# A change to a kernel

A Trainium2 kernel in raw Bass. Each change is traced through the code before it is run; then its result is given, and at the end why.

## The inputs

From the reference program:

~~~python
kernel_name = 'mk_gnn_resnorm_d2_gnn_r64_2a4d6d'
~~~

The reference program's inputs, by name, type and shape:

~~~text
x: float32 [512, 512]
src: int32 [16384]
dst: int32 [16384]
edge_attr_8: float32 [16384, 8]
edge_type_2: int32 [16384]
L0_gnn_Wq: float32 [512, 512]
L0_gnn_bq: float32 [512]
L0_gnn_Wk: float32 [512, 512]
L0_gnn_bk: float32 [512]
L0_gnn_Wv: float32 [512, 512]
L0_gnn_bv: float32 [512]
L0_gnn_Wo: float32 [512, 512]
L0_gnn_bo: float32 [512]
L0_gnn_ln1_g: float32 [512]
L0_gnn_ln1_b: float32 [512]
L0_gnn_ln2_g: float32 [512]
L0_gnn_ln2_b: float32 [512]
L0_gnn_W1: float32 [512, 1024]
L0_gnn_b1: float32 [1024]
L0_gnn_W2: float32 [1024, 512]
L0_gnn_b2: float32 [512]
L1_gnn_basis1: float32 [30, 512, 512]
L1_gnn_att1: float32 [2, 30]
L1_gnn_gate_w1: float32 [2, 512, 1]
L1_gnn_root1: float32 [512, 512]
L1_gnn_bias1: float32 [512]
L1_gnn_basis2: float32 [30, 512, 512]
L1_gnn_att2: float32 [2, 30]
L1_gnn_gate_w2: float32 [2, 512, 1]
L1_gnn_root2: float32 [512, 512]
L1_gnn_bias2: float32 [512]
~~~

## The kernel

This version passes the check below. Parts that the changes do not touch are left out, as marked.

~~~python
from contextlib import ExitStack
import concourse.bass as bass
from concourse import mybir
F32, BF16, F16 = mybir.dt.float32, mybir.dt.bfloat16, mybir.dt.float16
I32, U32 = mybir.dt.int32, mybir.dt.uint32
ALU = mybir.AluOpType
ACT = mybir.ActivationFunctionType
AX = mybir.AxisListType.X
RMAX = bass.bass_isa.ReduceOp.max
P = 128
N = 512
C = 512
# ... lines 13 to 20 stand in the diff
EC = EDGES // P
# ... lines 22 to 32 stand in the diff
RHS_W = UW * BIN
GROUPS = 4
BP = GROUPS * BASES
TILE_ROWS = 4
TILES = C // GROUPS // TILE_ROWS
RING = 4
NO_EDGE = 2.0 ** 100
# ... lines 40 to 46 stand in the diff
    return start, end - step + 1, step
def build(nc, x, src, dst, etype, attr, cols, rows, wq, wk, wv, wo, w1, w2, basis, att, gates, roots, out):
    edge_rows = nc.dram_tensor("edge_rows", (NS * P, FIELDS), F32).ap()
    w_rows = nc.dram_tensor("w_rows", (2, TYPES * GROUPS, P, C), F32).ap()
    ctx = ExitStack()
    with ctx:
        def sb(name, shape, dt=F32):
            return ctx.enter_context(nc.sbuf_tensor(name, shape, dt))
        def sem(name):
            return ctx.enter_context(nc.semaphore(name))
        dense = sb("dense", [P, NC * NM * N])
        mats = dense[:, :].rearrange("p (c a r) -> p c a r", c=NC, a=NM)
        qk = sb("qk", [P, 2 * H * N])
        q_t = qk[:, 0:H * N].rearrange("p (h n) -> p h n", h=H)
        k_t, heads_t = (qk[:, a * N:(a + NC) * N].rearrange("p (c n) -> p c n", c=NC) for a in (H, H + NC))
        v1 = sb("v1", [P, NC, H // 2, 3, D])
        x0 = sb("x0", [P, NC, C])
        ring = sb("ring", [P, RING, TILE_ROWS * C])
        wrows = sb("wrows", [P, 2, 2, C])
        pool_mem = sb("pool_mem", [P, 7200])
# ... lines 67 to 80 stand in the diff
        colv = sb("colv", [P, 4 * 6 + 8])
        bq_scaled = sb("bq_scaled", [P, NC])
        stats = sb("stats", [P, NC, 6])
        mv = sb("mv", [P, NC, 2])
        rstd = sb("rstd", [P, NC])
# ... lines 86 to 92 stand in the diff
            for s in shape:
                n *= s
            size = n * (2 if dt in (BF16, F16) else 4) // 4
            v = base[:, start:start + size]
            v = v if dt == F32 else v.bitcast(dt)
            if len(shape) == 2:
                v = v.rearrange("p (a b) -> p a b", a=shape[0])
# ... lines 100 to 111 stand in the diff
        attr_sb, at = carve(pool_mem, at, [EC, H])
# ... lines 113 to 143 stand in the diff
        none_t, none = probs, ring[:, 3, :].rearrange("p (c n) -> p c n", c=NC)
        row4 = wrows[:, :, :, :].rearrange("p a b n -> p (a b) n")
        wo_sb = ring[:, 0, :].rearrange("p (c n) -> p c n", c=NC)
        w1_sb = ring[:, 1:3, :].rearrange("p a n -> p (a n)").rearrange("p (c n) -> p c n", c=NC)
        w2_sb, root_a, w_a = mats[:, :, 0:2], mats[:, :, 2], mats[:, :, 3:5]
        w_b, root_b = mats[:, :, 5:7], mats[:, :, 7]
        z2, z2_t, x1 = q_t[:, 0:4], q_t[:, 4:8], k_t
        h1_t = exps[:, :, :, :].rearrange("p a c n -> p (a c) n")
        msgs, (junk, at) = exps, carve(pool_mem, H * N, [2, N])
# ... lines 153 to 177 stand in the diff
        score_mm, max_ready, exp_done = sem("score_mm"), sem("max_ready"), sem("exp_done")
        exp_mm, prob_done, value_mm, head_done = (sem(n) for n in (
            "exp_mm", "prob_done", "value_mm", "head_done"))
        late_in, wo_in, w1_in, w2_in = sem("late_in"), sem("wo_in"), sem("w1_in"), sem("w2_in")
        wa_in, wb_in = sem("wa_in"), sem("wb_in")
        x1_mm, gates_in = sem("x1_mm"), sem("gates_in")
        z2_ready, z2_mm, z2_ev = sem("z2_ready"), sem("z2_mm"), sem("z2_ev")
        h1_mm, h1_ev, x2_mm = sem("h1_mm"), sem("h1_ev"), sem("x2_mm")
        y_ready, y_mm, y_ev = sem("y_ready"), sem("y_mm"), sem("y_ev")
        gate_ready, gate_ev = sem("gate_ready"), sem("gate_ev")
# ... lines 188 to 198 stand in the diff
            for layer in range(2):
                rows_of = basis[layer].rearrange("b (g i) o -> (b g) (i o)", g=GROUPS)
                to = w_rows[layer].rearrange("g (m j) o -> g m j o", j=TILE_ROWS)
                def load_tiles(m):
                    for k in range(RING):
                        sp.wait_ge(basis_mm, m + (layer * TILES + k + 1))
                        sp.dma_start(ring[0:BP, k, :], rows_of[:, bass.ds((m + k) * (TILE_ROWS * C), TILE_ROWS * C)])\
                          .then_inc(basis_in[k], 16)
                def store_rows(m):
                    for half in range(2):
                        sp.wait_ge(basis_ev, m + (layer * TILES + 2 * half + 2 + EV0))
                        for j in range(TILE_ROWS):
                            sp.dma_start(to[:, bass.ds(m + 2 * half, 2), j, :],
                                         wrows[32 * j:32 * j + TYPES * GROUPS, half, :, :]).then_inc(w_out[half], 16)
# ... lines 213 to 226 left out
            for layer, (w_to, root_to, w_done) in enumerate(((w_a, root_a, wa_in), (w_b, root_b, wb_in))):
                sp.wait_ge(prob_done, (5, 8)[layer] * NC)
                for c in range(NC):
                    sp.dma_start(w_to[:, c], w_rows[layer].rearrange("(t c) p n -> p c t n", t=TYPES)[:, c]).then_inc(w_done, 16)
                sp.dma_start(root_to, roots[layer].rearrange("(c p) n -> p c n", p=P)).then_inc(w_done, 16)
            sp.wait_ge(head_done, H)
            sp.dma_start(gate_rows, gates.unsqueeze(0).to_broadcast([P, 2 * TYPES, C])).then_inc(gates_in, 16)
            for c in range(NC):
                sp.wait_ge(out_ready, c + 1)
                sp.dma_start(out[c * P:(c + 1) * P, :], g1_out[:, c, :]).then_inc(out_done, 16)
            sp.wait_ge(out_done, 16 * NC)
        @block.gpsimd
        def _(pool):
            pool.iota(iota_bin[:, :], [[1, NBIN]], base=0, channel_multiplier=0,
# ... lines 241 to 247 stand in the diff
                               pattern=[[-1, P]], channel_multiplier=1).then_inc(consts, 1)
# ... lines 249 to 271 stand in the diff
                pool.tensor_copy(stage_idx[:, half, :], edge_idx[:, bass.ds(j, 8)]).then_inc(staged, 1)
                pool.tensor_copy(stage_row[:, half, :, :], fields[:, bass.ds(j, 8), :]).then_inc(staged, 1)
                pool.wait_ge(staged, n)
                pool.sem_inc(stage_go, 1)
                for k in range(8):
                    pool.indirect_dma_start(
                        out=edge_rows, out_offset=bass.IndirectOffsetOnAxis(ap=stage_idx[:, half, k:k + 1], axis=0),
# ... lines 279 to 303 stand in the diff
            act.sem_inc(basis_ev, EV0)
            def roots_of_variance(n):
                for c in range(NC):
                    act.wait_ge(var_ready, NC * n + c + 1)
                    act.activation(rstd[:, c:c + 1], rstd[:, c:c + 1], ACT.Sqrt).then_inc(std_ready, 1)
            def basis_rows(half, n, turn):
                if turn is not None:
                    act.wait_ge(w_out[half], turn)
# ... lines 312 to 317 stand in the diff
            for c in range(NC):
                act.activation(z_t[:, c, :], ps[:, c, :], ACT.Identity, scale=colv[:, c:c + 1],
# ... lines 320 to 345 stand in the diff
            for k in range(STEPS):
                h, r = divmod(k, NC)
                act.wait_ge(max_ready, k + 1)
                if h >= 2:
                    act.wait_ge(exp_mm, NC * (h - 1))
                act.activation(exps[:, h % 2, r, :], ps[:, r, :], ACT.Exp, scale=-1.0,
                               bias=neg_max[:, h, r:r + 1]).then_inc(exp_done, 1)
            roots_of_variance(1)
            act.wait_ge(z2_mm, NC)
            for c in range(NC):
                act.activation(z2_t[:, c, :], ps[:, c, :], ACT.Identity, scale=colv[:, 16 + c:17 + c],
                               bias=colv[:, 20 + c:21 + c]).then_inc(z2_ev, 1)
# ... lines 358 to 361 left out
            for layer in range(2):
                to, done, ev = ((y_t, y_mm, y_ev), (g1_t, g1_mm, g1_ev))[layer]
# ... lines 364 to 366 left out
                act.wait_ge(gate_ready, layer + 1)
                act.activation(gate[:, :, :], gate_dot[:, :, :], ACT.Sigmoid).then_inc(gate_ev, 1)
                act.wait_ge(gate_ev, layer + 1)
                for g in range(TYPES * NC):
                    t, c = divmod(g, NC)
                    act.wait_ge(msg_mm, TYPES * NC * layer + g + 1)
                    act.activation(msgs[:, t, c, :], ps[:, 4 + c, :], ACT.Copy,
                                   scale=gate[:, c, t:t + 1]).then_inc(msg_ev, 1)
            roots_of_variance(3)
        @block.vector
        def _(dve):
            count = [0]
            def step(ins):
# ... lines 380 to 386 stand in the diff
            step(dve.tensor_tensor(onehot_bin, bin_f.unsqueeze(1).to_broadcast([P, NBIN, EC]),
                                   iota_bin[:, :].unsqueeze(2).to_broadcast([P, NBIN, EC]), ALU.is_equal))
            flat_oh = onehot_bin.rearrange("p b e -> p (b e)")
# ... lines 390 to 392 left out
            step(dve.memset(bin_base[:, 0:1], 0.0))
            step(dve.tensor_copy(bin_cum[:, 1:NBIN + 1], running[:, :, EC - 1:EC].rearrange("p b e -> p (b e)")))
            dve.tensor_tensor(bin_cnt[:, :], bin_cum[:, 1:NBIN + 1], bin_cum[:, 0:NBIN], ALU.subtract).then_inc(cnt_ready, 1)
# ... lines 396 to 422 stand in the diff
                    step(dve.reciprocal(rstd[:, c:c + 1], rstd[:, c:c + 1]))
                    dve.tensor_scalar(to[:, c, :], v[:, c, :], mv[:, c, 0:1], rstd[:, c:c + 1], ALU.subtract, ALU.mult)\
                       .then_inc(ready, 1)
                for c in range(NC):
                    arrive(c)
                    step(dve.bn_stats(stats[:, c, :], v[:, c, :]))
                    step(dve.bn_aggr(mv[:, c, :], stats[:, c, :]))
                    dve.tensor_scalar(rstd[:, c:c + 1], mv[:, c, 1:2], EPS, None, ALU.add).then_inc(var_ready, 1)
# ... lines 431 to 474 stand in the diff
            dve.sem_inc(slot_added, ADDED0)
# ... lines 476 to 490 stand in the diff
                dve.tensor_scalar(none_t[:, c, :], none_t[:, c, :], 0.0, NO_EDGE, ALU.is_equal, ALU.mult).then_inc(none_ready, 1)
            def largest(k):
                h, r = divmod(k, NC)
                dve.wait_ge(score_mm, k + 1)
                dve.tensor_tensor_reduce(out=ps[:, r, :], in0=ps[:, r, :], in1=none[:, r, :], scale=1.0, scalar=NO_EDGE,
                                         op0=ALU.add, op1=ALU.min, accum_out=neg_max[:, h, r:r + 1]).then_inc(max_ready, 1)
            def prob(k):
                h, c = divmod(k, NC)
                dve.wait_ge(exp_mm, k + 1)
                if h >= 1:
# ... lines 501 to 521 stand in the diff
                    step(dve.tensor_tensor(x0[:, k - STEPS, :], x0[:, k - STEPS, :], row4[:, 0, :], ALU.add))
            def bring_x1(c):
                dve.wait_ge(x1_mm, c + 1)
# ... lines 525 to 534 left out
            def gate_dots(layer, v, c):
                for t in range(TYPES):
                    ins = dve.tensor_tensor_reduce(out=junk[:, t, :], in0=v[:, c, :], in1=gate_rows[:, TYPES * layer + t, :],
                                                   scale=1.0, scalar=0.0, op0=ALU.mult, op1=ALU.add,
# ... lines 539 to 562 left out
        def _(pe):
            mm = nc.tensor.matmul
            def transpose_rows(v, r, bank, ready, done):
                pe.wait_ge(ready, r + 1)
                for c in range(NC):
                    last = nc.tensor.transpose(ps[:, bank + c, r * P:(r + 1) * P], v[:, r, c * P:(c + 1) * P], ident[:, :])
                last.then_inc(done, 1)
            def product(bank, pairs, done=None, start=True, stop=True):
                for i, (l, r) in enumerate(pairs):
                    last = mm(ps[:, bank, :], l, r, start=start and i == 0, stop=stop and i == len(pairs) - 1)
                if done is not None:
                    last.then_inc(done, 1)
            def then_transposes(make, v, bank, ready, done):
                for n in range(NC):
                    make(n)
                    if n >= 1:
                        transpose_rows(v, n - 1, bank, ready, done)
                transpose_rows(v, NC - 1, bank, ready, done)
            def basis_tile(layer, k, n, turn):
# ... lines 582 to 632 stand in the diff
                transpose_rows(none_t, r, 0, none_ready, none_mm)
            pe.wait_ge(basis_ev, 2 * TILES + EV0)
            def scores(k):
# ... lines 636 to 640 left out
                mm(ps[:, r, :], q_t[:, h, r * P:(r + 1) * P], k_t[:, h // 2, :], start=True, stop=True).then_inc(score_mm, 1)
            def transpose_exps(k):
# ... lines 643 to 646 left out
                for r in range(NC):
                    last = nc.tensor.transpose(ps[:, 4 + k % 2, r * P:(r + 1) * P], exps[:, h % 2, r, c * P:(c + 1) * P],
# ... lines 649 to 730 left out
~~~

## The check

Each version is built for the chip and then run in the instruction-level simulator with its race detector on. The run must end, and the outputs must be finite and agree with the reference within bounds. A version can fail by a data race, a semaphore race, a deadlock, NaN or inf, wrong values, a read of memory that it has not written, or a refusal by the build. The simulator fills memory that was never written with NaN and refuses most reads of bytes that still belong to an earlier tile.

## Change 1, to the kernel above

~~~diff
--- before.py
+++ after.py
@@ -13,8 +13,6 @@
 NC = C // P
 H = 8
 D = C // H
-SLOT_TURN = 16
-TILED = 128
 HID = 1024
 NH = HID // P
 EDGES = 16384
@@ -22,11 +20,17 @@
 TYPES = 2
 BASES = 30
 EPS = 1e-5
+QKV_BANKS = (0, 1, 2, 3, 6, 7)
 SCALE = 1.0 / 8.0
 BIN = 16
 NBIN = N // BIN
-NS = 160
-FIELDS = 12
+GROUP = 2 * P
+NS = 192
+PAIRS = NS // 2
+FIELDS = 15
+FIRST_SLOTS = 16
+FIRST = 24
+SLOT_TURN, TILED = 16, 32
 NM = H + TYPES
 UW = 3 * H + TYPES
 HI_W, LO_W = NM * BIN, H * BIN
@@ -40,7 +44,7 @@
 TINY = 1e-37
 STEPS = H * NC
 EXP_LAG, VALUE_LAG = 5, 7
-ADDED0, MM0, TILE0, EV0 = 2, 4, RING, 2
+ADDED0, MM0, TILE0, EV0 = 4, 4, RING, 2
 COLS = ["L0_gnn_ln1_g", "L0_gnn_ln1_b", "L0_gnn_bq", "L0_gnn_bk", "L0_gnn_ln2_g", "L0_gnn_ln2_b", "L0_gnn_b1"]
 ROWS = ["L0_gnn_bv", "L0_gnn_bo", "L0_gnn_b2", "L1_gnn_bias1", "L1_gnn_bias2"]
 def span(start, end, step):
@@ -67,14 +71,13 @@
         stage_idx = sb("stage_idx", [P, 2, 8], U32)
         stage_row = sb("stage_row", [P, 2, 8, FIELDS])
         ident = sb("ident", [P, P])
-        ident_b = sb("ident_b", [P, P], BF16)
         tri = sb("tri", [P, P])
         ones = sb("ones", [P, P])
-        zero_blk = sb("att_blk", [P, 2, 32])
+        att_blk = sb("att_blk", [P, 2, 32])
         iota_node = sb("iota_node", [P, N], F16)
-        iota_bin = sb("iota_bin", [P, NBIN])
-        iota_src = sb("iota_src", [P, BIN])
-        iota_slot = sb("iota_slot", [1, NS])
+        iota_bin = sb("iota_bin", [P, NBIN], F16)
+        iota_src = sb("iota_src", [P, BIN], BF16)
+        iota_pair = sb("iota_pair", [1, PAIRS])
         group_diff = sb("group_diff", [P, TYPES, GROUPS], I32)
         group_mask = sb("group_mask", [P, TYPES, GROUPS])
         att_sb = sb("att_sb", [BP, 2, TYPES])
@@ -86,7 +89,7 @@
         neg_max = sb("neg_max", [P, H, NC])
         gate_dot = sb("gate_dot", [P, NC, TYPES])
         gate = sb("gate", [P, NC, TYPES])
-        slot_off = sb("slot_off", [1, NS], I32)
+        pair_off = sb("pair_off", [1, PAIRS], I32)
         ps = ctx.enter_context(nc.psum_tensor("ps", [P, 8, 512], F32))
         def carve(base, start, shape, dt=F32):
             n = 1
@@ -100,12 +103,24 @@
             elif len(shape) == 3:
                 v = v.rearrange("p (a b c) -> p a b c", a=shape[0], b=shape[1])
             return v, start + size
-        onehot_bin, at = carve(dense, 0, [NBIN, EC])
-        running, at = carve(dense, at, [NBIN, EC])
+        onehot_bin, at = carve(dense, 0, [NBIN, EC], F16)
+        running, at = carve(dense, at, [NBIN, EC], F16)
+        places, at = carve(dense, at, [NBIN, EC])
         wqkv, at = carve(dense, at, [3, NC, C])
         z, at = carve(dense, at, [NC, C])
         z_t, at = carve(dense, at, [NC, N])
-        bv_row = dense[:, at:at + C]
+        bv_row, at = carve(dense, at, [C])
+        weight_f, at = carve(dense, at, [EC, H])
+        bin_cum, at = carve(dense, at, [NBIN + 1])
+        bin_base, at = carve(dense, at, [NBIN + 1])
+        bin_cnt, at = carve(dense, at, [NBIN])
+        bin_pairs_i, at = carve(dense, at, [NBIN], I32)
+        bin_pairs_s, at = carve(dense, at, [NBIN], I32)
+        bin_pairs, at = carve(dense, at, [NBIN])
+        bin_off, at = carve(dense, at, [NBIN])
+        bias_max, at = carve(dense, at, [H])
+        bias_top, at = carve(dense, at, [H])
+        assert at <= NC * NM * N
         src_i, at = carve(pool_mem, 0, [EC], I32)
         dst_i, at = carve(pool_mem, at, [EC], I32)
         typ_i, at = carve(pool_mem, at, [EC], I32)
@@ -113,31 +128,21 @@
         fields, at = carve(pool_mem, at, [EC, FIELDS])
         src_lo, at = carve(pool_mem, at, [EC], I32)
         src_hi, at = carve(pool_mem, at, [EC], I32)
-        bin_f, at = carve(pool_mem, at, [EC])
+        bin_f, at = carve(pool_mem, at, [EC], F16)
         pos, at = carve(pool_mem, at, [EC])
         pos_i, at = carve(pool_mem, at, [EC], I32)
         pos_lo, at = carve(pool_mem, at, [EC], I32)
         pos_hi, at = carve(pool_mem, at, [EC], I32)
         edge_idx, at = carve(pool_mem, at, [EC], U32)
-        filler = pool_mem[:, at:at + NS * FIELDS].rearrange("p (s f) -> p s f", f=FIELDS)
-        assert at + NS * FIELDS <= 7200
-        sort_mem = wrows[:, :, :, :].rearrange("p a b n -> p (a b n)")
-        bin_cum, at = sort_mem[:, 0:NBIN + 1], NBIN + 1
-        bin_base, at = sort_mem[:, at:at + NBIN + 1], at + NBIN + 1
-        bin_cnt, at = carve(sort_mem, at, [NBIN])
-        bin_slots_i, at = carve(sort_mem, at, [NBIN], I32)
-        bin_slots_s, at = carve(sort_mem, at, [NBIN], I32)
-        bin_slots, at = carve(sort_mem, at, [NBIN])
-        bin_off, at = carve(sort_mem, at, [NBIN])
-        bias_max, at = carve(sort_mem, at, [H])
-        bias_top, at = carve(sort_mem, at, [H])
+        filler, at = carve(pool_mem, at, [NS // 2, FIELDS])
+        fields_b = fields.rearrange("p e f -> p (e f)").bitcast(BF16).rearrange("p (e f) -> p e f", e=EC)
+        assert at <= 7200
         edges, at = carve(pool_mem, 0, [NS + 2, FIELDS])
-        factors, at = carve(pool_mem, at, [NS, UW], BF16)
+        edges_b = edges.rearrange("p s f -> p (s f)").bitcast(BF16).rearrange("p (s f) -> p s f", s=NS + 2)
+        targets, at = carve(pool_mem, at, [4, N], BF16)
+        rhs, at = carve(pool_mem, at, [4, RHS_W], BF16)
         in_bin, at = carve(pool_mem, at, [NS, BIN], BF16)
-        targets, at_t = carve(pool_mem, at, [4, N], BF16)
-        rhs, at_r = carve(pool_mem, at_t, [4, RHS_W], BF16)
-        weight_f, _ = carve(pool_mem, at, [NS, H])
-        assert at_r <= 7200 and at + NS * H <= 7200
+        assert at <= 7200
         exps, at = carve(pool_mem, 0, [2, NC, N])
         probs, at = carve(pool_mem, at, [NC, N])
         inv_sum, at = carve(pool_mem, at, [N])
@@ -153,25 +158,26 @@
         gate_rows, at = carve(pool_mem, at, [2 * TYPES, C])
         y, y_t, g1_out, g1_t = z2, z2_t, x1, heads_t
         assert at <= 7200
-        edges_in, attr_in, x_in, small_in = sem("edges_in"), sem("attr_in"), sem("x_in"), sem("small_in")
+        src_in, edges_in, attr_in, x_in, small_in = sem("src_in"), sem("edges_in"), sem("attr_in"), sem("x_in"), sem("small_in")
         wqkv_in = sem("wqkv_in")
         consts, bin_const = sem("consts"), sem("bin_const")
-        filled, fill_done = sem("filled"), sem("fill_done")
+        filled, fill_done, pool_done = sem("filled"), sem("fill_done"), sem("pool_done")
         dve_done = sem("dve_done")
         att_ready = sem("att_ready")
         basis_in = [sem(f"basis_in{i}") for i in range(RING)]
         basis_mm, basis_ev = sem("basis_mm"), sem("basis_ev")
         w_out = [sem(f"w_out{i}") for i in range(2)]
-        pmax_ready, top_ready = sem("pmax_ready"), sem("top_ready")
+        pmax_ready, top_ready, weight_ready = sem("pmax_ready"), sem("top_ready"), sem("weight_ready")
         bins_read, bq_ready = sem("bins_read"), sem("bq_ready")
-        cnt_ready, cnt_mm, idx_ready = sem("cnt_ready"), sem("cnt_mm"), sem("idx_ready")
+        cnt_ready, cnt_mm, idx_ready, fields_ready = sem("cnt_ready"), sem("cnt_mm"), sem("idx_ready"), sem("fields_ready")
+        src_lo_ready, dve_fields = sem("src_lo_ready"), sem("dve_fields")
         staged, stage_go = sem("staged"), sem("stage_go")
         scattered = [sem(f"scattered{i}") for i in range(2)]
         sorted_in = sem("sorted_in")
         var_ready, std_ready = sem("var_ready"), sem("std_ready")
         z_ready, z_mm, z_ev = sem("z_ready"), sem("z_mm"), sem("z_ev")
         qk_mm, qk_ev, v_mm, v_ev = sem("qk_mm"), sem("qk_ev"), sem("v_mm"), sem("v_ev")
-        w_exp, factor_ready = sem("w_exp"), sem("factor_ready")
+        in_bin_ready = sem("in_bin_ready")
         target_ready = sem("target_ready")
         rhs_ready, slot_mm, slot_added = sem("rhs_ready"), sem("slot_mm"), sem("slot_added")
         none_ready, none_mm, none_ev = sem("none_ready"), sem("none_mm"), sem("none_ev")
@@ -188,11 +194,24 @@
         msg_mm, msg_ev, agg_mm = sem("msg_mm"), sem("msg_ev"), sem("agg_mm")
         g1_ready, g1_mm, g1_ev = sem("g1_ready"), sem("g1_mm"), sem("g1_ev")
         out_ready, out_done = sem("out_ready"), sem("out_done")
-        n_consts = 11
+        n_consts, early_consts = 11, 6
+        def edge_fields(eng, e, done, base, last):
+            hi, types, mid, lo = (fields_b[:, e, 4 + a:4 + b] for a, b in (
+                (0, H), (H, H + TYPES), (H + TYPES, 2 * H + TYPES), (2 * H + TYPES, UW)))
+            eng.tensor_copy(fields[:, e, 0:1].rearrange("p e f -> p (e f)"), dst_i[:, e]).then_inc(done, 1)
+            eng.tensor_copy(fields[:, e, 1:2].rearrange("p e f -> p (e f)"), src_lo[:, e]).then_inc(done, 1)
+            first, second = (types[:, :, t:t + 1].rearrange("p e f -> p (e f)") for t in range(TYPES))
+            eng.tensor_scalar(first, typ_i[:, e], 0.0, None, ALU.is_equal).then_inc(done, 1)
+            eng.tensor_tensor(mid, weight_f[:, e], hi, ALU.subtract).then_inc(done, 1)
+            eng.wait_ge(done, base + 4)
+            eng.tensor_scalar(second, first, -1.0, 1.0, ALU.mult, ALU.add).then_inc(done, 1)
+            eng.tensor_tensor(weight_f[:, e], weight_f[:, e], hi, ALU.subtract).then_inc(done, 1)
+            eng.wait_ge(done, base + 6)
+            eng.tensor_tensor(lo, weight_f[:, e], mid, ALU.subtract).then_inc(last, 1)
         block = ctx.enter_context(nc.Block())
         @block.sync
         def _(sp):
-            sp.dma_start(src_i, src).then_inc(edges_in, 16)
+            sp.dma_start(src_i, src).then_inc(src_in, 16)
             sp.dma_start(attr_sb, attr).then_inc(attr_in, 16)
             sp.dma_start(dst_i, dst).then_inc(edges_in, 16)
             sp.dma_start(typ_i, etype).then_inc(edges_in, 16)
@@ -241,7 +260,9 @@
                       allow_small_or_imprecise_dtypes=True).then_inc(bin_const, 1)
             pool.memset(ones[:, :], 1.0).then_inc(consts, 1)
             pool.memset(ident[:, :], 0.0).then_inc(consts, 1)
-            pool.wait_ge(consts, 2)
+            pool.iota(group_diff[:, :, :], [[0, TYPES], [-1, GROUPS]], base=0, channel_multiplier=1).then_inc(consts, 1)
+            pool.memset(att_blk[:, :, :], 0.0).then_inc(consts, 1)
+            pool.wait_ge(consts, 4)
             pool.affine_select(out=tri[:, :], in_=ones[:, :], compare_op=ALU.is_gt, fill=0.0, base=0,
                                pattern=[[1, P]], channel_multiplier=-1).then_inc(consts, 1)
             pool.affine_select(out=ident[:, :], in_=ident[:, :], compare_op=ALU.not_equal, fill=1.0, base=0,
@@ -249,23 +270,28 @@
             pool.memset(filler, 0.0).then_inc(filled, 1)
             pool.wait_ge(filled, 1)
             pool.memset(filler[:, :, 1:2], -1.0).then_inc(filled, 1)
-            pool.memset(filler[:, :, 4:FIELDS], -80.0).then_inc(filled, 1)
-            pool.wait_ge(filled, 3)
-            pool.dma_start(edge_rows.rearrange("(p s) f -> p s f", s=NS), filler).then_inc(fill_done, 16)
+            pool.wait_ge(filled, 2)
+            for half in range(2):
+                pool.dma_start(edge_rows.rearrange("(k p s) f -> k p s f", k=2, p=P)[half], filler).then_inc(fill_done, 16)
+            pool.wait_ge(pmax_ready, 1)
+            pool.partition_all_reduce(bias_top, bias_max, P, RMAX).then_inc(pool_done, 1)
+            pool.wait_ge(pool_done, 1)
+            pool.tensor_scalar(bias_top, bias_top, -1.0, None, ALU.mult).then_inc(top_ready, 1)
+            pool.wait_ge(edges_in, 32)
+            pool.wait_ge(src_lo_ready, 1)
+            pool.wait_ge(weight_ready, H + 1)
+            edge_fields(pool, slice(0, FIRST), pool_done, 1, pool_done)
             pool.iota(iota_node[:, :], [[1, N]], base=0, channel_multiplier=0,
                       allow_small_or_imprecise_dtypes=True).then_inc(consts, 1)
             pool.iota(iota_src[:, :], [[1, BIN]], base=0, channel_multiplier=0,
                       allow_small_or_imprecise_dtypes=True).then_inc(consts, 1)
-            pool.iota(iota_slot[:, :], [[1, NS]], base=0, channel_multiplier=0,
+            pool.iota(iota_pair[:, :], [[1, PAIRS]], base=0, channel_multiplier=0,
                       allow_small_or_imprecise_dtypes=True).then_inc(consts, 1)
-            pool.iota(group_diff[:, :, :], [[0, TYPES], [-1, GROUPS]], base=0, channel_multiplier=1).then_inc(consts, 1)
-            pool.memset(zero_blk[:, :, :], 0.0).then_inc(consts, 1)
             pool.memset(q_t, 0.0).then_inc(consts, 1)
             pool.memset(v1[:, :, :, 1, :], 1.0).then_inc(consts, 1)
-            pool.wait_ge(pmax_ready, 1)
-            pool.partition_all_reduce(bias_top[:, :], bias_max[:, :], P, RMAX).then_inc(top_ready, 1)
             pool.wait_ge(idx_ready, 1)
-            pool.wait_ge(fill_done, 16)
+            pool.wait_ge(fill_done, 32)
+            pool.wait_ge(pool_done, 1 + 7)
             def scatter(j, half, turn, n):
                 if turn is not None:
                     pool.wait_ge(scattered[half], turn)
@@ -279,25 +305,33 @@
                         in_=stage_row[:, half, k, :], in_offset=None).then_inc(scattered[half], 16)
             for half in range(2):
                 scatter(8 * half, half, None, 2 * half + 2)
-            with pool.Fori(*span(16, EC, 16)) as j:
+            scatter(16, 0, 8 * 16, 6)
+            pool.wait_ge(idx_ready, 2)
+            pool.wait_ge(fields_ready, 1)
+            scatter(24, 1, 8 * 16, 8)
+            with pool.Fori(*span(32, EC, 16)) as j:
                 for half in range(2):
                     scatter(j + 8 * half, half, j * 8, j // 4 + (2 * half + 2))
             for i in range(2):
                 pool.wait_ge(scattered[i], EC // 2 * 16)
             pool.dma_start(edges[:, 0:NS, :], edge_rows.rearrange("(p s) f -> p s f", s=NS)).then_inc(sorted_in, 16)
-            pool.wait_ge(factor_ready, 1)
-            with pool.Fori(*span(0, NS, 4)) as s:
-                for k in range(4):
-                    pool.wait_ge(slot_mm, s + (k + 1))
-                    pool.tensor_tensor(
-                        rhs[:, k, :].rearrange("p (a r) -> p a r", r=BIN),
-                        factors[:, bass.ds(s + k, 1), :].rearrange("p s a -> p (s a)").unsqueeze(2).to_broadcast([P, UW, BIN]),
-                        in_bin[:, bass.ds(s + k, 1), :].to_broadcast([P, UW, BIN]), ALU.mult).then_inc(rhs_ready, 1)
+            def rhs_slots(start, end):
+                with pool.Fori(*span(start, end, 4)) as s:
+                    for k in range(4):
+                        pool.wait_ge(slot_mm, s + (k + 1))
+                        factors = edges_b[:, bass.ds(s + k, 1), 4:4 + UW].rearrange("p s a -> p (s a)")
+                        pool.tensor_tensor(
+                            rhs[:, k, :].rearrange("p (a r) -> p a r", r=BIN), factors.unsqueeze(2).to_broadcast([P, UW, BIN]),
+                            in_bin[:, bass.ds(s + k, 1), :].to_broadcast([P, UW, BIN]), ALU.mult).then_inc(rhs_ready, 1)
+            pool.wait_ge(in_bin_ready, 1)
+            rhs_slots(0, FIRST_SLOTS)
+            pool.wait_ge(in_bin_ready, 2)
+            rhs_slots(FIRST_SLOTS, NS)
         @block.scalar
         def _(act):
-            act.dma_start(x0[:, :, :], x.rearrange("(c p) n -> p c n", p=P)).then_inc(x_in, 16)
             act.dma_start(att_sb[:, :, :], att).then_inc(small_in, 16)
             act.dma_start(colv[:, :], cols).then_inc(small_in, 16)
+            act.dma_start(x0[:, :, :], x.rearrange("(c p) n -> p c n", p=P)).then_inc(x_in, 16)
             act.dma_start(bv_row, rows[0:1, :].to_broadcast([P, C])).then_inc(small_in, 16)
             for i, w in enumerate((wq, wk, wv)):
                 act.dma_start(wqkv[:, i], w.rearrange("(c p) n -> p c n", p=P)).then_inc(wqkv_in, 16)
@@ -312,6 +346,15 @@
                 for k in range(2):
                     act.wait_ge(basis_mm, n + (k + 1 + TILE0))
                     act.activation(wrows[:, half, k, :], ps[:, 4 + k, :], ACT.Copy).then_inc(basis_ev, 1)
+            act.wait_ge(attr_in, 16)
+            act.wait_ge(top_ready, 1)
+            for h in range(H):
+                act.activation(weight_f[:, :, h:h + 1], attr_sb[:, :, h:h + 1], ACT.Exp,
+                               bias=bias_top[:, h:h + 1]).then_inc(weight_ready, 1)
+            act.wait_ge(weight_ready, H)
+            act.activation(fields_b[:, :, 4:4 + H], weight_f, ACT.Copy).then_inc(weight_ready, 1)
+            for half in range(2):
+                basis_rows(half, 2 * half, None)
             roots_of_variance(0)
             act.wait_ge(small_in, 48)
             act.wait_ge(z_mm, NC)
@@ -320,26 +363,23 @@
                                bias=colv[:, 4 + c:5 + c]).then_inc(z_ev, 1)
             act.wait_ge(bq_ready, 1)
             act.wait_ge(consts, n_consts)
-            for g in range(2 * NC):
+            for g in range(3 * NC):
                 kind, m = divmod(g, NC)
-                act.wait_ge(qk_mm, g + 1)
+                bank = QKV_BANKS[g % len(QKV_BANKS)]
+                if kind < 2:
+                    act.wait_ge(qk_mm, g + 1)
                 if kind == 0:
                     for e in range(2):
                         own = slice(D * e, D * e + D)
-                        act.activation(q_t[own, 2 * m + e, :], ps[own, 4 + m, :], ACT.Identity, scale=-SCALE,
+                        act.activation(q_t[own, 2 * m + e, :], ps[own, bank, :], ACT.Identity, scale=-SCALE,
                                        bias=bq_scaled[own, m:m + 1]).then_inc(qk_ev, 1)
-                else:
-                    act.activation(k_t[:, m, :], ps[:, m, :], ACT.Identity, bias=colv[:, 12 + m:13 + m]).then_inc(qk_ev, 1)
-            for half in range(2):
-                basis_rows(half, 2 * half, None)
-            with act.Fori(*span(4, TILES, 4)) as m:
+                elif kind == 1:
+                    act.activation(k_t[:, m, :], ps[:, bank, :], ACT.Identity, bias=colv[:, 12 + m:13 + m]).then_inc(qk_ev, 1)
+                n = RING + 2 * g
+                basis_rows(g % 2, n, 64 * (n // RING))
+            with act.Fori(*span(TILES - RING, 2 * TILES, 4)) as m:
                 for half in range(2):
                     basis_rows(half, m + 2 * half, m * 16)
-            act.wait_ge(sorted_in, 16)
-            act.activation(weight_f, edges[:, 0:NS, 4:FIELDS], ACT.Exp).then_inc(w_exp, 1)
-            with act.Fori(*span(0, TILES, 4)) as m:
-                for half in range(2):
-                    basis_rows(half, m + (TILES + 2 * half), m * 16 + TILES * 16)
             for c in range(NC):
                 act.wait_ge(none_mm, NC)
                 act.activation(none[:, c, :], ps[:, c, :], ACT.Copy).then_inc(none_ev, 1)
@@ -380,7 +420,7 @@
                 count[0] += 1
                 ins.then_inc(dve_done, 1)
                 dve.wait_ge(dve_done, count[0])
-            dve.wait_ge(edges_in, 48)
+            dve.wait_ge(src_in, 16)
             dve.wait_ge(bin_const, 1)
             step(dve.tensor_scalar(src_hi, src_i, 4, None, ALU.logical_shift_right))
             step(dve.tensor_copy(bin_f, src_hi))
@@ -396,27 +436,25 @@
             dve.wait_ge(attr_in, 16)
             dve.tensor_reduce(bias_max[:, :], attr_sb.rearrange("p e h -> p h e"), AX, ALU.max).then_inc(pmax_ready, 1)
             dve.wait_ge(cnt_mm, 1)
-            step(dve.tensor_scalar(bin_slots_i[:, :], ps[:, 7, NBIN:2 * NBIN], float(P - 1), None, ALU.add))
-            step(dve.tensor_scalar(bin_slots_s[:, :], bin_slots_i[:, :], 7, None, ALU.logical_shift_right))
-            step(dve.tensor_copy(bin_slots[:, :], bin_slots_s[:, :]))
-            step(dve.tensor_tensor_scan(bin_base[:, 1:NBIN + 1], bin_slots[:, :], bin_slots[:, :], 0.0, ALU.add, ALU.max))
-            step(dve.scalar_tensor_tensor(bin_off[:, :], bin_base[:, 0:NBIN], float(P), ps[:, 7, 0:NBIN], ALU.mult, ALU.add))
+            step(dve.tensor_scalar(bin_pairs_i[:, :], ps[:, 7, NBIN:2 * NBIN], float(GROUP - 1), None, ALU.add))
+            step(dve.tensor_scalar(bin_pairs_s[:, :], bin_pairs_i[:, :], 8, None, ALU.logical_shift_right))
+            step(dve.tensor_copy(bin_pairs[:, :], bin_pairs_s[:, :]))
+            step(dve.tensor_tensor_scan(bin_base[:, 1:NBIN + 1], bin_pairs[:, :], bin_pairs[:, :], 0.0, ALU.add, ALU.max))
+            step(dve.scalar_tensor_tensor(bin_off[:, :], bin_base[:, 0:NBIN], float(GROUP), ps[:, 7, 0:NBIN], ALU.mult, ALU.add))
             dve.sem_inc(bins_read, 1)
             step(dve.scalar_tensor_tensor(bin_off[:, :], bin_off[:, :], -1.0, bin_cum[:, 0:NBIN], ALU.add, ALU.subtract))
-            step(dve.tensor_tensor(running, running, bin_off[:, :].unsqueeze(2).to_broadcast([P, NBIN, EC]), ALU.add))
-            step(dve.tensor_tensor(running, running, onehot_bin, ALU.mult))
-            step(dve.tensor_reduce(pos, running.rearrange("p b e -> p e b"), AX, ALU.add))
-            step(dve.tensor_copy(pos_i, pos))
-            step(dve.tensor_scalar(pos_lo, pos_i, P - 1, None, ALU.bitwise_and))
-            step(dve.tensor_scalar(pos_hi, pos_i, 7, None, ALU.logical_shift_right))
-            step(dve.scalar_tensor_tensor(edge_idx, pos_lo, float(NS), pos_hi, ALU.mult, ALU.add))
-            step(dve.tensor_scalar(src_lo, src_i, BIN - 1, None, ALU.bitwise_and))
-            for f, v in ((0, dst_i), (1, src_lo), (2, typ_i)):
-                step(dve.tensor_copy(fields[:, :, f:f + 1].rearrange("p e f -> p (e f)"), v))
-            step(dve.memset(fields[:, :, 3:4], 0.0))
-            dve.wait_ge(top_ready, 1)
-            dve.tensor_tensor(fields[:, :, 4:FIELDS], attr_sb, bias_top[:, :].unsqueeze(1).to_broadcast([P, EC, H]),
-                              ALU.subtract).then_inc(idx_ready, 1)
+            def edge_places(e, n):
+                here = places[:, :, 0:n]
+                step(dve.tensor_tensor(here, running[:, :, e], bin_off.unsqueeze(2).to_broadcast([P, NBIN, n]), ALU.add))
+                step(dve.tensor_tensor(here, here, onehot_bin[:, :, e], ALU.mult))
+                step(dve.tensor_reduce(pos[:, e], here.rearrange("p b e -> p e b"), AX, ALU.add))
+                step(dve.tensor_copy(pos_i[:, e], pos[:, e]))
+                step(dve.tensor_scalar(pos_lo[:, e], pos_i[:, e], P - 1, None, ALU.bitwise_and))
+                step(dve.tensor_scalar(pos_hi[:, e], pos_i[:, e], 7, None, ALU.logical_shift_right))
+                dve.scalar_tensor_tensor(edge_idx[:, e], pos_lo[:, e], float(NS), pos_hi[:, e],
+                                         ALU.mult, ALU.add).then_inc(idx_ready, 1)
+            dve.tensor_scalar(src_lo, src_i, BIN - 1, None, ALU.bitwise_and).then_inc(src_lo_ready, 1)
+            edge_places(slice(0, FIRST), FIRST)
             def norm(n, v, to, ready, arrive):
                 def finish(c):
                     dve.wait_ge(std_ready, NC * n + c + 1)
@@ -431,44 +469,42 @@
                     if c >= 1:
                         finish(c - 1)
                 finish(NC - 1)
-            dve.wait_ge(x_in, 16)
-            norm(0, x0, z, z_ready, lambda c: None)
-            dve.wait_ge(consts, n_consts)
+            dve.wait_ge(consts, early_consts)
             step(dve.tensor_scalar(group_diff[:, :, :], group_diff[:, :, :], GROUPS - 1, None, ALU.bitwise_and))
             step(dve.tensor_scalar(group_mask[:, :, :], group_diff[:, :, :], 0.0, None, ALU.is_equal))
             dve.wait_ge(small_in, 48)
             for layer in range(2):
                 dve.tensor_tensor(
-                    zero_blk[0:BP, layer, 0:TYPES * GROUPS].rearrange("p (t g) -> p t g", t=TYPES), group_mask[0:BP, :, :],
+                    att_blk[0:BP, layer, 0:TYPES * GROUPS].rearrange("p (t g) -> p t g", t=TYPES), group_mask[0:BP, :, :],
                     att_sb[:, layer, :].unsqueeze(2).to_broadcast([BP, TYPES, GROUPS]), ALU.mult).then_inc(att_ready, 1)
-            step(dve.tensor_copy(ident_b[:, :], ident[:, :]))
             dve.tensor_scalar(bq_scaled[:, :], colv[:, 8:12], -SCALE, None, ALU.mult).then_inc(bq_ready, 1)
-            cmp = dense[0:1, 0:NS * NBIN].rearrange("p (s b) -> p s b", b=NBIN)
-            step(dve.tensor_tensor(cmp, bin_base[0:1, 0:NBIN].unsqueeze(1).to_broadcast([1, NS, NBIN]),
-                                   iota_slot[:, :].unsqueeze(2).to_broadcast([1, NS, NBIN]), ALU.is_le))
-            slot_f = dense[0:1, NS * NBIN:NS * NBIN + NS]
-            step(dve.tensor_reduce(slot_f, cmp, AX, ALU.add))
-            step(dve.tensor_scalar(slot_off[:, :], slot_f, -1.0, float(BIN), ALU.add, ALU.mult))
+            dve.wait_ge(x_in, 16)
+            norm(0, x0, z, z_ready, lambda c: None)
+            edge_places(slice(FIRST, EC), EC - FIRST)
+            dve.wait_ge(edges_in, 32)
+            dve.wait_ge(src_lo_ready, 1)
+            dve.wait_ge(weight_ready, H + 1)
+            edge_fields(dve, slice(FIRST, EC), dve_fields, 0, fields_ready)
+            dve.wait_ge(consts, n_consts)
+            cmp = dense[0:1, 0:PAIRS * NBIN].rearrange("p (s b) -> p s b", b=NBIN)
+            dve.wait_ge(idx_ready, 2)
+            step(dve.tensor_tensor(cmp, bin_base[0:1, 0:NBIN].unsqueeze(1).to_broadcast([1, PAIRS, NBIN]),
+                                   iota_pair[:, :].unsqueeze(2).to_broadcast([1, PAIRS, NBIN]), ALU.is_le))
+            pair_f = dense[0:1, PAIRS * NBIN:PAIRS * NBIN + PAIRS]
+            step(dve.tensor_reduce(pair_f, cmp, AX, ALU.add))
+            step(dve.tensor_scalar(pair_off[:, :], pair_f, -1.0, float(BIN), ALU.add, ALU.mult))
             for c in range(NC):
                 dve.wait_ge(v_mm, c + 1)
-                dve.tensor_tensor(v1[:, c, :, 0:3:2, :], ps[:, 4 + c, :].rearrange("p (m e d) -> p m e d", e=2, d=D),
+                dve.tensor_tensor(v1[:, c, :, 0:3:2, :], ps[:, QKV_BANKS[(2 * NC + c) % len(QKV_BANKS)], :].rearrange("p (m e d) -> p m e d", e=2, d=D),
                                   bv_row.rearrange("p (m e d) -> p m e d", e=2, d=D), ALU.add).then_inc(v_ev, 1)
             dve.wait_ge(v_ev, NC)
             step(dve.memset(dense[:, :], 0.0))
             dve.wait_ge(sorted_in, 16)
             step(dve.memset(edges[:, NS:NS + 2, :], 0.0))
-            hi, mid, lo = (factors[:, :, a:a + H] for a in (0, H + TYPES, 2 * H + TYPES))
-            step(dve.tensor_tensor(in_bin, edges[:, 0:NS, 1:2].to_broadcast([P, NS, BIN]),
-                                   iota_src[:, :].unsqueeze(1).to_broadcast([P, NS, BIN]), ALU.is_equal))
-            step(dve.tensor_scalar(factors[:, :, H:H + 1], edges[:, 0:NS, 2:3], 0.0, None, ALU.is_equal))
-            step(dve.tensor_scalar(factors[:, :, H + 1:H + 2], edges[:, 0:NS, 2:3], 0.0, None, ALU.not_equal))
-            dve.wait_ge(w_exp, 1)
-            step(dve.tensor_copy(hi, weight_f))
-            step(dve.tensor_tensor(weight_f, weight_f, hi, ALU.subtract))
-            step(dve.tensor_copy(mid, weight_f))
-            step(dve.tensor_tensor(weight_f, weight_f, mid, ALU.subtract))
-            dve.tensor_copy(lo, weight_f).then_inc(factor_ready, 1)
-            dve.wait_ge(factor_ready, 1)
+            for start, end in ((0, FIRST_SLOTS), (FIRST_SLOTS, NS)):
+                n = end - start
+                dve.tensor_tensor(in_bin[:, start:end, :], edges[:, start:end, 1:2].to_broadcast([P, n, BIN]),
+                                  iota_src[:, :].unsqueeze(1).to_broadcast([P, n, BIN]), ALU.is_equal).then_inc(in_bin_ready, 1)
             def target(s, k):
                 dve.tensor_scalar(targets[:, k, :], iota_node[:, :], edges[:, bass.ds(s, 1), 0:1].rearrange("p s f -> p (s f)"),
                                   None, ALU.is_equal).then_inc(target_ready, 1)
@@ -476,15 +512,17 @@
             target(0, 0)
             target(1, 1)
             with dve.Fori(*span(0, NS, 8)) as s:
-                for k in range(8):
+                for k in range(0, 8, 2):
                     target(s + (k + 2), (k + 2) % 4)
-                    offset = dve.value_load(slot_off[0:1, bass.ds(s + k, 1)], min_val=0, max_val=N - BIN)
-                    dve.wait_ge(slot_mm, s + (k + 1 + MM0))
+                    target(s + (k + 3), (k + 3) % 4)
+                    offset = dve.value_load(pair_off[0:1, bass.ds(s // 2 + k // 2, 1)], min_val=0, max_val=N - BIN)
+                    dve.wait_ge(slot_mm, s + (k + 2 + MM0))
                     dve.wait_ge(slot_added, s + (k + ADDED0))
                     to = mats.rearrange("p c a r -> p (c a) r")[:, :, bass.ds(offset, BIN)]\
                         .rearrange("p (b a) r -> p b a r", b=2)
-                    got = ps[:, 2 * (k % 2):2 * (k % 2) + 2, 0:2 * HI_W].rearrange("p b (a r) -> p b a r", r=BIN)
-                    dve.tensor_tensor(to, got, to, ALU.add).then_inc(slot_added, 1)
+                    bank = k % 4
+                    got = ps[:, bank:bank + 2, 0:2 * HI_W].rearrange("p b (a r) -> p b a r", r=BIN)
+                    dve.tensor_tensor(to, got, to, ALU.add).then_inc(slot_added, 2)
             dve.wait_ge(slot_added, NS + ADDED0)
             for c in range(NC):
                 step(dve.tensor_tensor(none_t[:, c, :], mats[:, c, H, :], mats[:, c, H + 1, :], ALU.add))
@@ -501,21 +539,23 @@
                     dve.wait_ge(value_mm, k + 1 - NC)
                 dve.tensor_tensor(probs[:, c, :], ps[:, 4 + k % 2, :], mats[:, c, h, :], ALU.mult).then_inc(prob_done, 1)
             def head_out(h):
-                o, e = ps[:, 6 + h % 2, :], h % 2
-                mine, others = slice(D * e, D * e + D), slice(D * (1 - e), D * (1 - e) + D)
-                dve.wait_ge(value_mm, NC * (h + 1))
-                step(dve.tensor_scalar(inv_sum[mine], o[others], TINY, None, ALU.max))
-                step(dve.reciprocal(inv_sum[mine], inv_sum[mine]))
-                dve.tensor_tensor(heads_t[mine, h // 2, :], o[mine], inv_sum[mine], ALU.mult).then_inc(head_done, 1)
-                dve.wait_ge(head_done, h + 1)
+                halves = [(slice(D * e, D * e + D), slice(D * (1 - e), D * (1 - e) + D)) for e in range(2)]
+                for e, (mine, others) in enumerate(halves):
+                    dve.wait_ge(value_mm, NC * (h + e + 1))
+                    step(dve.tensor_scalar(inv_sum[mine], ps[others, 6 + e, :], TINY, None, ALU.max))
+                step(dve.reciprocal(inv_sum, inv_sum))
+                for e, (mine, others) in enumerate(halves):
+                    dve.tensor_tensor(heads_t[mine, h // 2, :], ps[mine, 6 + e, :], inv_sum[mine],
+                                      ALU.mult).then_inc(head_done, 1)
+                dve.wait_ge(head_done, h + 2)
             dve.wait_ge(none_ev, NC)
             for k in range(STEPS + VALUE_LAG + 1):
                 if k < STEPS:
                     largest(k)
                 if 0 <= k - EXP_LAG < STEPS:
                     prob(k - EXP_LAG)
-                if k - VALUE_LAG > 0 and (k - VALUE_LAG) % NC == 0:
-                    head_out((k - VALUE_LAG) // NC - 1)
+                if k - VALUE_LAG > 0 and (k - VALUE_LAG) % (2 * NC) == 0:
+                    head_out((k - VALUE_LAG) // NC - 2)
                 if k == STEPS:
                     dve.wait_ge(late_in, 16)
                 if STEPS <= k < STEPS + NC:
@@ -582,51 +622,66 @@
                 pe.wait_ge(basis_in[k], turn)
                 pe.wait_ge(basis_ev, n + 1)
                 for j in range(TILE_ROWS):
-                    last = mm(ps[32 * j:32 * j + 32, 4 + k % 2, :], zero_blk[0:BP, layer, :],
+                    last = mm(ps[32 * j:32 * j + 32, 4 + k % 2, :], att_blk[0:BP, layer, :],
                               ring[0:BP, k, j * C:(j + 1) * C], start=True, stop=True)
                 last.then_inc(basis_mm, 1)
             pe.sem_inc(basis_mm, TILE0)
             pe.sem_inc(slot_mm, MM0)
-            pe.wait_ge(consts, n_consts)
+            pe.wait_ge(consts, early_consts)
             pe.wait_ge(cnt_ready, 1)
             mm(ps[:, 7, 0:NBIN], tri[:, :], bin_cnt[:, :], start=True, stop=True)
             mm(ps[:, 7, NBIN:2 * NBIN], ones[:, :], bin_cnt[:, :], start=True, stop=True).then_inc(cnt_mm, 1)
+            pe.wait_ge(att_ready, 2)
+            for n in range(RING):
+                basis_tile(0, n, n, 16)
             for r in range(NC):
                 transpose_rows(z, r, 0, z_ready, z_mm)
             pe.wait_ge(wqkv_in, 48)
             pe.wait_ge(z_ev, NC)
             pe.wait_ge(bins_read, 1)
-            for g in range(2 * NC):
+            for g in range(3 * NC):
                 kind, m = divmod(g, NC)
-                product((4, 0)[kind] + m, [(wqkv[:, kind, c, m * P:(m + 1) * P], z_t[:, c, :]) for c in range(NC)], qk_mm)
-            for n in range(NC):
-                pe.wait_ge(qk_ev, 2 * (n + 1))
-                product(4 + n, [(z_t[:, c, n * P:(n + 1) * P], wqkv[:, 2, c, :]) for c in range(NC)], v_mm)
-            pe.wait_ge(v_ev, 2)
-            pe.wait_ge(att_ready, 2)
-            with pe.Fori(*span(0, TILES, RING)) as m:
+                bank = QKV_BANKS[g % len(QKV_BANKS)]
+                if g >= len(QKV_BANKS):
+                    f = g - len(QKV_BANKS)
+                    pe.wait_ge(qk_ev, 2 * (f + 1) if f < NC else NC + f + 1)
+                own = slice(m * P, (m + 1) * P)
+                if kind < 2:
+                    product(bank, [(wqkv[:, kind, c, own], z_t[:, c, :]) for c in range(NC)], qk_mm)
+                else:
+                    product(bank, [(z_t[:, c, own], wqkv[:, 2, c, :]) for c in range(NC)], v_mm)
+                for n in range(RING + 2 * g, RING + 2 * g + 2):
+                    basis_tile(0, n % RING, n, 16 * (n // RING + 1))
+            for n in range(TILES - RING, TILES):
+                basis_tile(0, n % RING, n, 16 * (n // RING + 1))
+            with pe.Fori(*span(TILES, 2 * TILES - TILED // RING, RING)) as m:
                 for k in range(RING):
-                    basis_tile(0, k, m + k, m * (16 // RING) + 16)
+                    basis_tile(1, k, m + k, m * (16 // RING) + 16)
+            pe.wait_ge(qk_ev, 3 * NC)
+            pe.wait_ge(v_ev, NC)
             def slot(s, k):
                 pe.wait_ge(target_ready, s + (k + 1))
                 pe.wait_ge(rhs_ready, s + (k + 1))
-                pe.wait_ge(slot_added, s + (k + 1))
+                if k % 2 == 0:
+                    pe.wait_ge(slot_added, s + (k + 2))
                 for c in range(NC):
-                    o = ps[:, 2 * (k % 2) + c // 2, HI_W * (c % 2):HI_W * (c % 2) + HI_W]
+                    bank = k // 2 % 2 * 2 + c // 2
+                    o = ps[:, bank, HI_W * (c % 2):HI_W * (c % 2) + HI_W]
                     t = targets[:, k % 4, c * P:(c + 1) * P]
-                    mm(o, t, rhs[:, k % 4, 0:HI_W], start=True, stop=False)
+                    mm(o, t, rhs[:, k % 4, 0:HI_W], start=k % 2 == 0 and c % 2 == 0, stop=False)
                     mm(o[:, 0:LO_W], t, rhs[:, k % 4, HI_W:HI_W + LO_W], start=False, stop=False)
-                    last = mm(o[:, 0:LO_W], t, rhs[:, k % 4, HI_W + LO_W:RHS_W], start=False, stop=True)
+                    last = mm(o[:, 0:LO_W], t, rhs[:, k % 4, HI_W + LO_W:RHS_W], start=False,
+                              stop=k % 2 == 1 and c % 2 == 1)
                 last.then_inc(slot_mm, 1)
             with pe.Fori(*span(0, TILED, SLOT_TURN)) as s:
                 for k in range(SLOT_TURN):
                     slot(s, k)
                     if k % 4 == 3:
                         t = k // 4
-                        m = s // (SLOT_TURN // RING) + t
-                        basis_tile(1, t, m + TILES, s + (TILES * 16 // RING + 16))
-            with pe.Fori(*span(TILED, NS, 4)) as s:
-                for k in range(4):
+                        first = 2 * TILES - TILED // RING
+                        basis_tile(1, t, s // (SLOT_TURN // RING) + (first + t), s + (first * 16 // RING + 16))
+            with pe.Fori(*span(TILED, NS, 8)) as s:
+                for k in range(8):
                     slot(s, k)
             pe.wait_ge(slot_added, NS + ADDED0)
             for r in range(NC):
~~~

### Trace

1. The diff, hunk by hunk.
 - Constants: NS 160→192, PAIRS 96, FIELDS 15, GROUP 256, FIRST 24, FIRST_SLOTS 16, TILED 32, ADDED0 4, QKV_BANKS.
 - Tensors: `ident_b` goes; `iota_bin` F16, `iota_src` BF16; `iota_pair`, `pair_off` replace slot ones.
 - Carves: sort scratch moves from `wrows` to `dense`; `weight_f` to `dense`; `edges_b` holds bf16 factors.
 - Semaphores: `src_in`, `pool_done`, `weight_ready`, `fields_ready`, `src_lo_ready`, `dve_fields`, `in_bin_ready`; new `edge_fields`.
 - Pool: constants reordered, filler in two DMAs, reduction negated, fields for 24 edges, scatter in parts, rhs in two parts.
 - ACT: exponentials early, basis evictions between Q/K/V.
 - DVE: positions in two parts, pair offsets, one add per two slots, heads finished in pairs.
 - PE: basis tiles among products, six banks, accumulation over two slots.

2. Space inside carves. `dense` has 4*10*512 = 20480 words. The named pieces: 2048+2048+4096+6144+2048+2048+512+1024 = 19968, plus 33+33+5*32+16 = 242, giving 20210. `pool_mem` before sorting: 384+1024+1920+256+64+640+1440 = 5728. Afterwards: 2910+1024+832+1536 = 6302, below 7200. Separately allocated tensors shrink on balance.

3. Field layout. FIELDS 15 words are 30 bf16; `4:4+UW` is 4:30. Are hi, types, mid, lo in the order of the rhs? They are 8, 2, 8, 8, with UW 26, as `HI_W` = 160 and `LO_W` = 128 need. In `edge_fields`, four increments precede `base + 4`, two more precede `base + 6`; `mid` has read `weight_f` before its in-place write. On Pool base is 1, so the last gives 8, matching `1 + 7`. Packed words with a zero high half are subnormal floats; the copy is F32 to F32, and no exponent is all ones.

4. Weight production. ACT increments `weight_ready` 8 times, waits 8, copies hi, making 9. Pool and DVE wait `H + 1`. `bias_top` is negated before `top_ready`. ACT's bias therefore gives exp(attr-max). Pool writes edges 0:24, DVE 24:128: disjoint bytes.

5. Does moving constants strand a wait? Early increments: ones, ident, group_diff, att_blk, tri, ident select = 6. Later: node, src, pair, q_t, v1 = 5, total 11. PE and early DVE need only the first six. Pool's later constants need ACT weights, which need `top_ready`, from DVE `pmax_ready`; no ring.

6. Positions. `running` in F16 counts at most 128 per partition, exact. Its scan is among left-out lines, so whether the builder minds an F16 scan output is not decided by printed lines. `places` is F32. Row index is (pos&127)*192+(pos>>7). Worst case slots: 2*(64+31) = 190, below 192. `pair_off` reaches 31*16 = 496, the stated maximum. `cmp` covers words 0:3072 and `pair_f` up to 3168, over one-hot and running, whose last reads are stepped by DVE before.

7. Scatter counts. Calls use n = 2, 4, 6, 8, then j=32 gives 10 and 12; last j=112 gives 30 and 32. Turn at j=32 is 256, two batches of eight at 16. The first three batches read edges 0:24, covered by `idx_ready` 1 and `pool_done` 8. The rest follow `idx_ready` 2 and `fields_ready`. Filler waits the full 32, and neither half overlaps the other in DRAM.

8. Basis stream. Tiles 0..3 run first, 4+2g and 5+2g for g=0..11 reach 27, then 28..31, 32..55, and 56..63 in slots. Turn at tile 56 is 240 = 16*15; at 60 it is 256. ACT: g=0, n=4, turn 64; g=11, n=26, turn 384; Fori m=28 waits 448, seven stores of 64. Could PE and ACT wait on each other? Tile 5+2g needs `basis_ev` 6+2g, i.e. 4+2g evictions, which ACT has made by trip g-1. Tiles 0..3 precede the z transposes, and ACT's four evictions precede the square roots; DVE gives `att_ready` before norm. This closes.

9. Q/K/V banks. g=6 reuses bank 0 after `qk_ev` 2; g=9 bank 3 after 8; g=10 bank 6 after 9; g=11 bank 7 after 10. DVE reads V from 2, 3, 6, 7, the same formula. Basis keeps banks 4 and 5. Counts in bank 7 are protected by `bins_read`. Before slots PE waits `qk_ev` 12 and `v_ev` 4, so banks 0..3 are free.

10. Clearing `dense`. Are weights, bias or products still being read at the memset? DVE has waited `v_mm` 4 (PE products finished in order), `weight_ready` 9, and `consts` 11, incremented by Pool instructions behind its `edge_fields`; each Q7 core works through its share in order. `v_ev` covers `bv_row`. No reader is left. The edges DMA follows `fields_ready`, all staged copies and scattered counts, so the pool_mem overlay is ordered too.

11. Slot loop. DVE starts `slot_added` at 4. Trip s=0,k=0: targets 2,3; wait slot_mm 6, both slots done; add, value 6. PE slot 4 waits 6, so pair 0 is out of banks 0,1. Middle s=96,k=4: wait slot_mm 106, banks 0,1, pair index 50; PE slot 100 waits 102, pair 48 added. Last s=184,k=6: targets 192,193 come from zeroed edges, over buffers of slots 188,189, already done. Final value 196 = NS+4. Rhs reuse k waits for the slot four earlier. `in_bin_ready` 1 and 2 cover 0:16 and 16:192 and follow `sorted_in`.

12. PSUM flags: does c=1 add stale data with no start? At even k, c=0 clears the whole 2 KiB bank for all quadrants; columns 160:320 therefore overwrite on first touch. The c=1 matmul does not clear c=0's bits. Odd k accumulates in both. The Trainium skill's PSUM page states this idiom: the first matmul in the bank clears, disjoint columns follow without the flag. Both slots of a pair share a bin since bases are multiples of 256.

13. Heads. `head_out` runs at k=15, 23, 31, 39 for heads 0, 2, 4, 6; range has 40 trips. At k=15 prob(10) needs value_mm 7, inside head 1. The wait asks for 4 then 8, both from probs issued by then. Whether PE reaches score 15 and exp 10 before blocking at value 8 lies in left-out lines; the lags 5 and 7 make all three fall in step 15. Both halves of `inv_sum` are written before the full reciprocal, and `head_done` rises only after each bank's last read.

14. Weighing. Every count traced agrees and each overlay has an ordering. The riskiest new access is the c=1 accumulation without start, closed by `start=k % 2 == 0 and c % 2 == 0` clearing the bank first. Remaining doubt lies in left-out PE value lines and the F16 scan. The forecast is a pass.

Verdict before the run: it passes the check (chance of passing: 82 in 100).

### Result

The version passed the check.

## Why change 1 passed

A near version failed with a data race:

~~~text
RaceCondition: Single-core race (core 0)
READ(pool_mem) without proper synchronization with prior op WRITE(pool_mem) which is Pool instruction #27, but this READ is only synchronized with Pool instructions through #26.
Prior Instruction I-341 :  PL TensorTensor wait:S[pool_done]>=7 out=[dt.bfloat16@pool_mem_set+2838:[[14400, 128], [30, 24], [1, 8]]] in=[dt.float32@dense_set+18944:[[20480, 128], [1, 192]], dt.bfloat16@pool_mem_set+2830:[[14400, 128], [30, 24], [1, 8]]] op=AluOpType.subtract  update:S[fields_ready]++1
Current Instruction I-350 :  PL TensorCopy out=[dt.float32@stage_row_set:[[240, 128], [1, 120]]] in=[dt.float32@pool_mem_set+1408:[[7200, 128], [1, 120]]]  update:S[staged]++1
~~~

From that version to this one (the hunks that bear on the fault; one other is left out):

~~~diff
--- before.py
+++ after.py
@@ -196,5 +196,5 @@
         out_ready, out_done = sem("out_ready"), sem("out_done")
         n_consts, early_consts = 11, 6
-        def edge_fields(eng, e, done, base):
+        def edge_fields(eng, e, done, base, last):
             hi, types, mid, lo = (fields_b[:, e, 4 + a:4 + b] for a, b in (
                 (0, H), (H, H + TYPES), (H + TYPES, 2 * H + TYPES), (2 * H + TYPES, UW)))
@@ -208,5 +208,5 @@
             eng.tensor_tensor(weight_f[:, e], weight_f[:, e], hi, ALU.subtract).then_inc(done, 1)
             eng.wait_ge(done, base + 6)
-            eng.tensor_tensor(lo, weight_f[:, e], mid, ALU.subtract).then_inc(fields_ready, 1)
+            eng.tensor_tensor(lo, weight_f[:, e], mid, ALU.subtract).then_inc(last, 1)
         block = ctx.enter_context(nc.Block())
         @block.sync
@@ -281,5 +281,5 @@
             pool.wait_ge(src_lo_ready, 1)
             pool.wait_ge(weight_ready, H + 1)
-            edge_fields(pool, slice(0, FIRST), pool_done, 1)
+            edge_fields(pool, slice(0, FIRST), pool_done, 1, pool_done)
             pool.iota(iota_node[:, :], [[1, N]], base=0, channel_multiplier=0,
                       allow_small_or_imprecise_dtypes=True).then_inc(consts, 1)
@@ -292,4 +292,5 @@
             pool.wait_ge(idx_ready, 1)
             pool.wait_ge(fill_done, 32)
+            pool.wait_ge(pool_done, 1 + 7)
             def scatter(j, half, turn, n):
                 if turn is not None:
@@ -307,5 +308,5 @@
             scatter(16, 0, 8 * 16, 6)
             pool.wait_ge(idx_ready, 2)
-            pool.wait_ge(fields_ready, 2)
+            pool.wait_ge(fields_ready, 1)
             scatter(24, 1, 8 * 16, 8)
             with pool.Fori(*span(32, EC, 16)) as j:
@@ -484,5 +485,5 @@
             dve.wait_ge(src_lo_ready, 1)
             dve.wait_ge(weight_ready, H + 1)
-            edge_fields(dve, slice(FIRST, EC), dve_fields, 0)
+            edge_fields(dve, slice(FIRST, EC), dve_fields, 0, fields_ready)
             dve.wait_ge(consts, n_consts)
             cmp = dense[0:1, 0:PAIRS * NBIN].rearrange("p (s b) -> p s b", b=NBIN)
@@ -668,7 +669,8 @@
                     o = ps[:, bank, HI_W * (c % 2):HI_W * (c % 2) + HI_W]
                     t = targets[:, k % 4, c * P:(c + 1) * P]
-                    mm(o, t, rhs[:, k % 4, 0:HI_W], start=k % 2 == 0, stop=False)
+                    mm(o, t, rhs[:, k % 4, 0:HI_W], start=k % 2 == 0 and c % 2 == 0, stop=False)
                     mm(o[:, 0:LO_W], t, rhs[:, k % 4, HI_W:HI_W + LO_W], start=False, stop=False)
-                    last = mm(o[:, 0:LO_W], t, rhs[:, k % 4, HI_W + LO_W:RHS_W], start=False, stop=k % 2 == 1)
+                    last = mm(o[:, 0:LO_W], t, rhs[:, k % 4, HI_W + LO_W:RHS_W], start=False,
+                              stop=k % 2 == 1 and c % 2 == 1)
                 last.then_inc(slot_mm, 1)
             with pe.Fori(*span(0, TILED, SLOT_TURN)) as s:
~~~

The place most easily broken is the handoff on Pool from `edge_fields` for edges 0:24 to the first `scatter`. The near version incremented `fields_ready` on the last subtract, and `fields_ready` was awaited only after `scatter(16, 0, 8 * 16, 6)`, so three batches were staged first.

The message names the pair. I-341 writes `lo` at bf16 offset 2838 (word 1408 doubled, plus 4 + 18) after `pool_done` 7. I-350 copies 120 words, eight edges of 15, from word 1408. Only instructions through #26 were covered; the subtract is #27.

Here `last` is `pool_done`. One reduction and seven field increments make 8, and `pool.wait_ge(pool_done, 1 + 7)` stands before every staging copy. DVE alone now raises `fields_ready`, so 1 suffices before batch 24.

The deciding rule: program order on Pool does not order this read, as the message shows; a wait or an explicit drain must. The Trainium skill's GPSIMD page names the hazard for partitions another core wrote. Both operands here start at partition 0, so it does not show chip harm; not run there.

The near version also set `start=k % 2 == 0` for every c. By the PSUM page, c=1 would clear c=0's bits and odd slots would overwrite c=0 sums: likely wrong values on the chip, not run there.

The trace in hindsight. The forecast was right. Step 7 decided it: edges 0:24 are "covered by `idx_ready` 1 and `pool_done` 8", with step 3 recounting the 8. Step 12 closed the second difference, the start flag. Step 6 left the F16 scan open and step 13 guessed that "all three fall in step 15", both over left-out lines; the pass settles that the build accepts the scan and that the simulated run ends. The final step ranked the start flag as the riskiest access; the near run stopped at the Pool handoff instead.

To carry over. When work moves onto Pool and a later Pool instruction reads its result, check that a wait or an explicit drain covers the last writer before the first reader, and not only before a later batch; the wait inside the helper covers all but its last instruction.
